# A change to a kernel

A Trainium2 kernel in raw Bass. Each change is traced through the code before it is run; then its result is given, and at the end why.

## The inputs

The reference program's inputs, by name, type and shape:

~~~text
x: float32 [64, 32, 256]
itok_B_1_198: int32 [64]
itok_B_0_6: int32 [64]
itok_Bx257_0_4111: int32 [64, 257]
itok_B_37_3939: int32 [64]
itok_B_0_3: int32 [64]
L0_cond_weights: float32 [200, 32, 32]
L0_ffn_W1: float32 [1024, 256]
L0_ffn_W2: float32 [256, 1024]
L0_ffn_W3: float32 [1024, 256]
L1_cond_W: float32 [256, 256]
L1_cond_A: float32 [8, 16, 256]
L1_cond_Bm: float32 [8, 256, 16]
L1_cond_scalings: float32 [8]
L1_ffn_gate: float32 [256, 32]
L1_ffn_gate_up_proj: float32 [32, 256, 192]
L1_ffn_down_proj: float32 [32, 96, 256]
L2_cond_Wq: float32 [256, 256]
L2_cond_Wk: float32 [128, 256]
L2_cond_Wv: float32 [128, 256]
L2_cond_Wo: float32 [256, 256]
L2_cond_q_norm_scale: float32 [32]
L2_cond_k_norm_scale: float32 [32]
L2_cond_k_blocks: float32 [4112, 4, 16, 32]
L2_cond_v_blocks: float32 [4112, 4, 16, 32]
L2_ffn_Wr: float32 [256, 1]
L2_ffn_br: float32 [1]
L2_ffn_W1: float32 [256, 1024]
L2_ffn_b1: float32 [1024]
L2_ffn_W2: float32 [1024, 256]
L2_ffn_b2: float32 [256]
L3_cond_W_base: float32 [256, 256]
L3_cond_Wt: float32 [256, 256]
L3_cond_A: float32 [4, 16, 256]
L3_cond_B_w: float32 [4, 256, 16]
L3_cond_Wp: float32 [256, 256]
L3_cond_scaling: float32 [4]
L3_ffn_gate_w: float32 [8, 256]
L3_ffn_w1: float32 [8, 352, 256]
L3_ffn_w2: float32 [8, 256, 176]
L3_ffn_shared_gate_up_w: float32 [1408, 256]
L3_ffn_shared_down_w: float32 [256, 704]
L3_ffn_shared_gate_w: float32 [1, 256]
~~~

## The kernel

This version passes the check below. Parts that the changes do not touch are left out, as marked.

~~~python
from contextlib import ExitStack
import numpy as np
import concourse.bass as bass
from concourse import mybir
ALU = mybir.AluOpType
ACT = mybir.ActivationFunctionType
F32 = mybir.dt.float32
BF16 = mybir.dt.bfloat16
FR = mybir.dt.float32r
I32 = mybir.dt.int32
X = mybir.AxisListType.X
P = 128
B, S, D = 64, 32, 256
T = B * S
KD = D // P
NT = T // P
CH = 512
NCH = T // CH
TPC = CH // P
BPT, BPC = P // S, CH // S
H0 = 1024
E1, K1, F1 = 32, 4, 96
E3, K3, F3, FS = 8, 2, 176, 704
R = 16
G, GS, HD = 4, 2, 32
BLOCK, WINDOW, NBLK, NROWS = 16, 128, 257, 4112
WB = WINDOW // BLOCK + S // BLOCK + 1
WK = WB * BLOCK
NEWB = S // BLOCK + 1
SEGS = NEWB * B
WG = 8
WGR = WG * WB
ROW = BLOCK * 2 * G * HD
KW = G * HD
SEL = 4
H2 = 1024
EPS = 1e-6
FAR = float(2 ** 17)
MASKED = -1e30
def pieces(total):
    return [min(P, total - a) for a in range(0, total, P)]
class Moe:
    def __init__(self, experts, chosen, shared, rank, total, step0, chunk0, acc0, piece0, split_down, high0):
        self.E, self.K, self.Z = experts, chosen, rank
        self.EW = experts + shared
        self.RW = self.EW + self.EW % 2
        self.shared = shared
        self.total = total
        self.widths = pieces(total)
        self.M = len(self.widths)
        self.step0, self.chunk0, self.acc0, self.piece0 = step0, chunk0, acc0, piece0
        self.split_down, self.high0 = split_down, high0
        self.links = 18 if shared else 16
M0 = H0 // P
SLOTS = 3
# ... lines 56 to 59 left out
TAIL_LINKS = 17
O_CREDIT = 16
MAGIC = 1.5 * 2 ** 23
TWO_PI_HI = 6.28125
TWO_PI_LO = float(2 * np.pi - 6.28125)
def constants():
# ... lines 66 to 72 left out
    seg_j, seg_b = np.repeat(np.arange(NEWB), B), np.tile(np.arange(B), NEWB)
    c = np.arange(WK)
    sel_t, sel_b = np.repeat(np.arange(TPC), BPT * SEL), np.tile(np.repeat(np.arange(BPT), SEL), TPC)
    def rows(x):
        return np.broadcast_to(np.asarray(x, np.float32).reshape(1, -1), (P, np.size(x)))
    late = {
# ... lines 79 to 87 left out
        "rank": rows(np.tile(np.arange(SEL), TPC * BPT)),
# ... lines 89 to 103 left out
    def sels(L, owner):
        x = np.zeros((P, L.M * P), np.float32)
        for j in range(3):
            x[j * L.EW + owner, np.arange(L.total)] = 1
        return x
# ... lines 109 to 115 left out
    def pack(d):
        at, out, o = {}, [], 0
        for name, x in d.items():
            x = np.asarray(x, np.float32).reshape(P, -1)
            at[name] = (o, x.shape[1])
            o += x.shape[1]
            out.append(x)
        return at, np.ascontiguousarray(np.concatenate(out, axis=1))
    return pack(late), pack(first), pack(cast)
class Chain:
    def __init__(self, eng, sem, base=0):
        self.eng, self.sem, self.base, self.n = eng, sem, base, 0
    def link(self, ins):
        self.n += 1
        ins.then_inc(self.sem, 1)
        self.eng.wait_ge(self.sem, self.base + self.n)
def build(nc, a):
    (late_at, _), (first_at, _), (cast_at, _) = constants()
    with ExitStack() as ctx:
        base = {}
        def sb(name, shape, dt=F32):
            base[name] = -(-nc.sbuf_base // 32) * 32
            return ctx.enter_context(nc.sbuf_tensor(name, shape, dt))
        def rounded(name, host, word, shape):
            assert word % 8 == 0
            return nc.alloc_sbuf_tensor_at(name, [P] + shape, FR, offset=base[host] + 4 * word).ap()
        def sem(name):
            return ctx.enter_context(nc.semaphore(name))
        ps = ctx.enter_context(nc.psum_tensor("ps", [P, 8, 512], F32))
        newblk = nc.dram_tensor("newblk", (SEGS, ROW), F32).ap()
        tab_d = nc.dram_tensor("tab_d", (B, WB), F32).ap()
        dest_d = nc.dram_tensor("dest_d", (B, NEWB * BLOCK), F32).ap()
        tok_d = nc.dram_tensor("tok_d", (B, S), I32).ap()
# ... lines 149 to 151 left out
        big = sb("big", [P, 2 * KD * N3 + L3.M * D])
        l1_gate = big[:, 0:KD * N1].rearrange("p (k n) -> p k n", k=KD)
        l1_up = big[:, KD * N1:2 * KD * N1].rearrange("p (k n) -> p k n", k=KD)
        l3_gate = big[:, 0:KD * N3].rearrange("p (k n) -> p k n", k=KD)
        l3_up = big[:, KD * N3:2 * KD * N3].rearrange("p (k n) -> p k n", k=KD)
        l3_down = big[:, 2 * KD * N3:].rearrange("p (m n) -> p m n", n=D)
        stage = big[:, 0:2 * ROW].rearrange("p (j n) -> p j n", j=2)
        rest = big[:, 2 * ROW:]
        early = sb("early", [P, 12288])
# ... lines 161 to 182 left out
        F = {n: mid[:, 3072 + o:3072 + o + w] for n, (o, w) in first_at.items()}
# ... lines 184 to 186 left out
        wqkv = mid[:, 0:1024].rearrange("p (k n) -> p k n", k=KD)
# ... lines 188 to 195 left out
        l1_gateh, l1_gatel = rounded("l1_gateh", "early", 0, [KD, N1]), rounded("l1_gatel", "big", 0, [KD, N1])
        l1_uph = [rounded("l1_uph0", "yT", 0, [N1]), rounded("l1_uph1", "mid", 0, [N1])]
        l1_upl = rounded("l1_upl", "big", KD * N1, [KD, N1])
        l3_gateh, l3_gatel = rounded("l3_gateh", "early", 0, [KD, N3]), rounded("l3_gatel", "big", 0, [KD, N3])
        l3_uph, l3_upl = rounded("l3_uph", "early", KD * N3, [KD, N3]), rounded("l3_upl", "big", KD * N3, [KD, N3])
        l3_down2 = [rounded("l3_downh", "mid", 0, [L3.M, D]), rounded("l3_downl", "big", 2 * KD * N3, [L3.M, D])]
        late = sb("late", [P, sum(w for _, w in late_at.values())])
        C = {n: late[:, o:o + w] for n, (o, w) in late_at.items()}
# ... lines 204 to 218 left out
        work = sb("work", [P, 2560])
        silu = work[:, 0:1536].rearrange("p (s n) -> p s n", s=SLOTS)
        hid = [work[:, 1536:2048], work[:, 2048:2560], mid[:, 4096:4608]]
        hidh = [rounded("hidh0", "work", 1536, [CH]), rounded("hidh1", "work", 2048, [CH]),
                rounded("hidh2", "mid", 4096, [CH])]
        hidh3 = hidh[0:2] + [rounded("hidh3", "yT", 1024, [CH])]
        hidl = rounded("hidl", "mid", 4608, [SLOTS, CH])
        prod = work[:, 2048:2560]
        wdiag = work[:, 0:2048].rearrange("p (i n) -> p i n", n=P)
        raw3 = work[:, 0:1280].rearrange("p (k n) -> p k n", k=KD)
        ycur = sb("ycur", [P, KD, CH])
        yhigh = rounded("yhigh", "ycur", 0, [KD, CH])
        ylow1 = rounded("ylow1", "mid", 3072, [KD, CH])
        ylow3 = rounded("ylow3", "yT", 0, [KD, CH])
        routerh = sb("routerh", [P, KD * L1.EW], FR)
        routerl = sb("routerl", [P, KD * L1.EW], FR)
# ... lines 235 to 247 left out
        awt = sb("awt", [P, KD, 64])
        wpb = sb("wpb", [64, D])
# ... lines 250 to 279 left out
        names = ("late cast x xrows cond w0 w2 small1 big1 down1 ints first small2 small2b l2w raw3 big3 sel3 kvt "
# ... lines 281 to 283 left out
                 "chain1 chain3 chain2 prep amask tabst tabld destst destld tokst tokld seggot segst rowps "
                 "rowsb trig angles fold folds foldg xs_ready qkv_ready squared ssq_ready root_ready v_ready "
                 "normed gained rot_ready roped qps_ready qsb_ready scattered ropesteps qklinks "
                 "curidx curidx2 gold0 gold1 gnew0 gnew1 shuf0 shuf1 kt_ps kt_sb qbd_ready s_ps nb_ready p_ready rr_ready pn_ready "
                 "pt_ps pt_sb o_ps o_sb qzero ytok_ps ytok_sb ldiag_ready lrow_ps lex_ready lexe_ready "
                 "pick_ready fx_ps fx_sb pwt_ps pwt_sb h_ps h_sb outl_ps outl_sb fin_ready fint_ps fint_sb s_out "
                 "stdlinks mlinks qkv_end passed ylow_ready hfull_ready hhigh_ready w0h w0l downh1 w1h w1l w3h w3l wqkv gu_done routed3 rowused masked keys").split()
        s = {n: sem(n) for n in names}
        def split_matmul(out, weights, rows, start, stop):
            (wh, wl), (xh, xl) = weights, rows
            for n, (w, x) in enumerate(((wh, xh), (wh, xl), (wl, xh))):
                last = nc.tensor.matmul(out, w, x, start=start and n == 0,
                                        stop=stop and n == 2)
            return last
        def pe_gate_up(m, w, gate, up, ylow=ylow1):
            cols = slice(m * P, m * P + w)
            for bank, weights in ((m % 2, gate), (2 + m % 2, up)):
                for k in range(KD):
                    last = split_matmul(ps[0:w, bank, :], [x[:, cols] for x in weights[k]],
                                        (yhigh[:, k, :], ylow[:, k, :]), k == 0, k == KD - 1)
            last.then_inc(s["gu_ready"], 1)
        def pe_down(pe, m, w, down, split, step, last_m, high=hidh):
            pe.wait_ge(s["hid_ready"], step + m + 1)
            for d in range(KD):
                cols = slice(d * P, (d + 1) * P)
                if not split:
                    last = nc.tensor.matmul(ps[:, 6 + d, :], down[0:w, m, cols], hid[m % SLOTS][0:w, :],
                                            start=(m == 0), stop=(m == last_m))
                else:
                    last = split_matmul(ps[:, 6 + d, :], [x[0:w, m, cols] for x in down],
                                        (high[m % SLOTS][0:w, :], hidl[0:w, m % SLOTS, :]), m == 0, m == last_m)
            if m == last_m:
                last.then_inc(s["acc_ready"], 1)
        def act_high(act, m, w, step, high=hidh):
            act.wait_ge(s["hfull_ready"], step + m + 1)
            nc.scalar.activation(high[m % SLOTS][0:w, :], silu[0:w, m % SLOTS, :], ACT.Copy)\
                .then_inc(s["hhigh_ready"], 1)
        def dve_low(dve, m, w, step, high=hidh):
            dve.wait_ge(s["hhigh_ready"], step + m + 1)
            nc.vector.tensor_tensor(hidl[0:w, m % SLOTS, :], silu[0:w, m % SLOTS, :], high[m % SLOTS][0:w, :],
                                    ALU.subtract).then_inc(s["hid_ready"], 1)
        def act_silu(act, m, w, step):
            act.wait_ge(s["gu_ready"], step + m + 1)
            nc.scalar.activation(silu[0:w, m % SLOTS, :], ps[0:w, m % 2, :], ACT.Silu).then_inc(s["silu_ready"], 1)
        def dve_residual(dve, tc, acc0):
            dve.wait_ge(s["acc_ready"], tc + acc0 + 1)
            for d in range(KD):
                cols = xT[:, d, bass.ds(tc * CH, CH)]
                last = nc.vector.tensor_tensor(cols, ps[:, 6 + d, :], cols, ALU.add)
            last.then_inc(s["acc_used"], 1)
# ... lines 334 to 356 left out
            def spread(m):
                w = L.widths[m]
                nc.tensor.matmul(ps[0:w, 4 + m % 2, :], selb[0:3 * L.EW, m * P:m * P + w], partsT[0:3 * L.EW, :],
                                 start=True, stop=True).then_inc(s["w_ready"], 1)
# ... lines 361 to 385 left out
        def moe_act(act, L, tc):
            step, n = tc * L.M + L.step0, tc + L.chunk0
            act.wait_ge(s["y_ready"], n + 1)
            for d in range(KD):
                last = nc.scalar.activation(yhigh[:, d, :], ps[:, 2 + d, :], ACT.Copy)
            last.then_inc(s["ycur_ready"], 1)
            act.wait_ge(s["shifted"], n + 1)
            last = nc.scalar.activation(rt[1][:, 0:TPC * L.E], rt[0][:, 0:TPC * L.E], ACT.Exp)
            if L.shared:
                last = nc.scalar.activation(rcol[:, 3, :], rcol[:, 4, :], ACT.Exp, scale=-1.0)
            last.then_inc(s["exp_ready"], 1)
            act_silu(act, 0, L.widths[0], step)
            act_silu(act, 1, L.widths[1], step)
            act.wait_ge(s["partsT_ready"], n + 1)
            nc.scalar.activation(partsT[0:3 * L.EW, :], ps[:, 5, :].bitcast(BF16)[0:3 * L.EW, 0:CH],
                                 ACT.Copy).then_inc(s["partsT_used"], 1)
            for m in range(2, L.M):
                if L.split_down:
                    for h in range(0 if m == 2 else m - 1, m):
                        act_high(act, h, L.widths[h], tc * L.M + L.high0, hidh3)
                act_silu(act, m, L.widths[m], step)
            if L.split_down:
                act_high(act, L.M - 1, L.widths[-1], tc * L.M + L.high0, hidh3)
        def moe_dve(dve, L, li, tc, chain_sem):
# ... lines 410 to 422 left out
            E, EW = L.E, L.EW
            flat = TPC * E
            def tiles(x, e=E):
                return x[:, 0:TPC * e].rearrange("p (t e) -> p t e", t=TPC)
            def over(col, e=E):
                return col.broadcast_to([P, TPC, e])
# ... lines 429 to 431 left out
            nc.vector.sem_inc(s["passed"], 1)
# ... lines 433 to 474 left out
                    nc.vector.tensor_tensor(row, row, ps[0:w, 4 + m % 2, :], ALU.mult).then_inc(s["hfull_ready"], 1)
# ... lines 476 to 480 left out
        SC = 1.0 / 16.0
        block = ctx.enter_context(nc.Block())
        TURNED = 16 * 2 * BPT
        @block.sync
        def _(sp):
            nc.sync.sem_inc(s["shuf1"], TURNED)
# ... lines 487 to 510 left out
            sp.dma_start(rest[0:B, 4402:4450], dest_d).then_inc(s["destld"], 16)
            sp.wait_ge(s["tokst"], 1)
            sp.dma_start(tok_d, rest[0:B, 4450:4482].bitcast(I32)).then_inc(s["tokld"], 16)
            sp.wait_ge(s["tokld"], 16)
            with nc.allow_non_contiguous_dma(reason="2048 words"):
                sp.dma_start(tok_i[:, :], tok_d.rearrange("(i b) t -> (b t) i", b=BPT)).then_inc(s["tokld"], 16)
            sp.wait_ge(s["seggot"], 32)
            sp.dma_start(newblk[0:P, :], stage[:, 0, :]).then_inc(s["segst"], 16)
            sp.dma_start(newblk[P:SEGS, :], stage[0:B, 1, :]).then_inc(s["segst"], 16)
            sp.wait_ge(s["segst"], 32)
            sp.wait_ge(s["tokst"], 1)
            sp.dma_start(l1_gate, a["gate1"]).then_inc(s["big1"], 16)
            sp.dma_start(l1_up, a["up1"]).then_inc(s["big1"], 16)
            sp.wait_ge(s["acc_used"], NCH)
            sp.dma_start(l1_down, a["down1"]).then_inc(s["down1"], 16)
            sp.wait_ge(s["acc_used"], 2 * NCH)
            sp.dma_start(mid[:, 0:1024], a["l2w"][:, 0:1024]).then_inc(s["wqkv"], 16)
            k0 = first_at["key"][0]
            assert first_at["keyless"][0] == k0 + WK
            sp.dma_start(zm[:, 0:2 * WK], a["first"][:, k0:k0 + 2 * WK]).then_inc(s["keys"], 16)
            sp.dma_start(mid[:, 1024:5632], a["l2w"][:, 1024:5632]).then_inc(s["l2w"], 16)
            sp.dma_start(big[:, 0:2 * KD * N3], a["gu3"]).then_inc(s["big3"], 16)
            sp.wait_ge(s["masked"], 1)
            with sp.Fori(0, NCH) as tc:
                for t in range(TPC):
                    slot = t % 2
                    sp.wait_ge(s["gnew0" if slot == 0 else "gnew1"], (tc * 2 + t // 2 + 1) * 16)
                    nc.sync.sem_inc(s["passed"], 1)
                    sp.wait_ge(s["o_ps"], tc * BPC + (O_CREDIT - BPC + BPT * (t + 1)))
                    for q in range(BPT):
                        for h, (i0, i1) in enumerate(((0, 6), (6, WB))):
                            sp.dma_start(kv2[t][0:(i1 - i0) * BLOCK, h, q, :],
                                         kvw[slot * 64 + q * WB + i0:slot * 64 + q * WB + i1, :, :])\
                                .then_inc(s["shuf0" if slot == 0 else "shuf1"], 16)
            sp.wait_ge(s["acc_used"], 3 * NCH)
            sp.dma_start(raw3, a["raw3"]).then_inc(s["raw3"], 16)
            sp.dma_start(l3_down, a["down3"]).then_inc(s["big3"], 16)
            with sp.Fori(0, NCH) as tc:
                sp.wait_ge(s["acc_used"], tc + 3 * NCH + 1)
                sp.dma_start(a["out"][:, :, bass.ds(tc * CH, CH)], xT[:, :, bass.ds(tc * CH, CH)])\
                    .then_inc(s["s_out"], 16)
            sp.wait_ge(s["s_out"], 16 * NCH)
        @block.gpsimd
        def _(pool):
            def gather(out, src, idx, signal, **kw):
                nc.gpsimd.indirect_dma_start(
                    out=out, out_offset=None, in_=src, in_offset=bass.IndirectOffsetOnAxis(ap=idx, axis=0), **kw
                ).then_inc(signal, 16)
            nc.gpsimd.memset(work[:, 0:2048], 0.0).then_inc(s["wzero"], 1)
            pool.wait_ge(s["condx"], 1)
            for i in range(NT):
                gather(wrows[:, i, :], a["cond_w"], cond_x[:, i:i + 1], s["wrows"])
            o1, o2 = cast_at["identb"][0], cast_at["sel1"][0]
            pool.dma_start(identb[:, :], a["cast"][:, o1:o1 + P]).then_inc(s["castb"], 16)
            pool.dma_start(tselb[:, :, :], a["cast"][:, o1 + P:o2].rearrange("p (q n) -> p q n", q=BPT))\
                .then_inc(s["castb"], 16)
            pool.dma_start(selb[:, :], a["cast"][:, o2:o2 + L1.M * P]).then_inc(s["castb"], 16)
            pool.wait_ge(s["condidx"], 1)
            gather(stage[:, 0, :], a["cache"], seg_i[:, 0:1], s["seggot"])
            gather(stage[0:B, 1, :], a["cache"], seg_i[0:B, 1:2], s["seggot"])
            pool.wait_ge(s["segst"], 32)
            pool.wait_ge(s["tokld"], 32)
            for c in range(NCH):
                pool.wait_ge(s["roped"], c + 1)
                pool.wait_ge(s["v_ready"], c + 1)
                for t in range(TPC):
                    i = c * TPC + t
# ... lines 578 to 580 left out
                    ).then_inc(s["scattered"], 16)
                pool.wait_ge(s["scattered"], (c + 1) * (16 * TPC))
            pool.wait_ge(s["scattered"], 16 * NT)
            pool.wait_ge(s["qkv_end"], 1)
            nc.gpsimd.memset(Qbd, 0.0).then_inc(s["qzero"], 1)
            pool.wait_ge(s["qzero"], 1)
            o3 = cast_at["sel3"][0]
            pool.dma_start(selb[:, 0:L3.M * P], a["cast"][:, o3:o3 + L3.M * P]).then_inc(s["sel3"], 16)
            def old_blocks(t):
                slot = t % 2
                gather(early[slot * 64:slot * 64 + BPT * WB, 0:ROW], a["cache"], cur_i[0:BPT * WB, 4 + t:5 + t],
                       s["gold0" if slot == 0 else "gold1"])
            def new_blocks(tc, t):
                slot = t % 2
                pool.wait_ge(s["gold0" if slot == 0 else "gold1"], (tc * 2 + t // 2 + 1) * 16)
                nc.gpsimd.sem_inc(s["passed"], 1)
                gather(early[slot * 64:slot * 64 + BPT * WB, 0:ROW], newblk, cur_i[0:BPT * WB, 8 + t:9 + t],
                       s["gnew0" if slot == 0 else "gnew1"], bounds_check=SEGS - 1, oob_is_err=False)
            with pool.Fori(0, NCH) as tc:
                nc.gpsimd.tensor_copy(cur_i[0:BPT * WB, 4:8], win_i[:, bass.ds(tc * TPC, TPC)])
                nc.gpsimd.tensor_copy(cur_i[0:BPT * WB, 8:12], new_i[:, bass.ds(tc * TPC, TPC)])\
                    .then_inc(s["curidx2"], 1)
                pool.wait_ge(s["curidx2"], tc + 1)
                nc.gpsimd.sem_inc(s["passed"], 1)
                for t in range(TPC):
                    if t >= 1:
                        new_blocks(tc, t - 1)
                        pool.wait_ge(s["shuf0" if t % 2 == 0 else "shuf1"],
                                     (tc * 2 + t // 2) * TURNED + (TURNED if t % 2 else 0))
                        nc.gpsimd.sem_inc(s["passed"], 1)
                    old_blocks(t)
                new_blocks(tc, TPC - 1)
                pool.wait_ge(s["shuf0"], (tc * 2 + 2) * TURNED)
                pool.wait_ge(s["gnew1"], (tc * 2 + 2) * 16)
                nc.gpsimd.sem_inc(s["passed"], 1)
        @block.scalar
        def _(act):
            act.wait_ge(s["folds"], 1)
            nc.scalar.activation(sinb[:], sinb[:], ACT.Sin)
            nc.scalar.activation(cosb[:], cosb[:], ACT.Sin).then_inc(s["trig"], 1)
            for g in range(0, 8, 2):
                act.wait_ge(s["y0"], g + 1)
# ... lines 623 to 625 left out
            act.wait_ge(s["w0"], 16)
            nc.scalar.activation(l0_high, early[:, 0:4096], ACT.Copy).then_inc(s["w0h"], 1)
            act.wait_ge(s["had"], 1)
            nc.scalar.activation(l0_down2[0], ps[:, 0:4, :].rearrange("p c (m n) -> p (c m) n", n=D), ACT.Copy).then_inc(s["down0"], 1)
            with act.Fori(0, NCH) as tc:
                act.wait_ge(s["gu_done"], tc + 1)
                nc.scalar.activation(yhigh, yT[:, :, bass.ds(tc * CH, CH)], ACT.Copy).then_inc(s["ycur_ready"], 1)
                for m in range(M0 + 1):
                    if m >= 1:
                        act_high(act, m - 1, P, tc * M0)
                    if m < M0:
                        act_silu(act, m, P, tc * M0)
            act.wait_ge(s["acc_used"], NCH)
            act.wait_ge(s["big1"], 32)
            act.wait_ge(s["tokst"], 1)
            for k in range(KD):
                nc.scalar.activation(l1_gateh[:, k, :], l1_gate[:, k, :], ACT.Copy).then_inc(s["w1h"], 1)
                nc.scalar.activation(l1_uph[k], l1_up[:, k, :], ACT.Copy).then_inc(s["w1h"], 1)
            with act.Fori(0, NCH) as tc:
                moe_act(act, L1, tc)
            def rows_in(c):
                nc.scalar.activation(ycur[:, :, :], xT[:, :, c * CH:(c + 1) * CH], ACT.Copy).then_inc(s["xs_ready"], 1)
            def queries_out(c):
                act.wait_ge(s["qps_ready"], c + 1)
                nc.scalar.activation(qT[:, :, c * CH:(c + 1) * CH], ps[:, 4:6, :], ACT.Copy)\
                    .then_inc(s["qsb_ready"], 1)
            act.wait_ge(s["acc_used"], 2 * NCH)
            rows_in(0)
            for c in range(NCH):
# ... lines 655 to 657 left out
                if c >= 2:
                    act.wait_ge(s["scattered"], (c - 1) * (16 * TPC))
                nc.scalar.activation(kvrow[c % 2][:, :, KW:2 * KW], ps[:, 0:4, 384:512], ACT.Copy)\
                    .then_inc(s["v_ready"], 1)
                if c + 1 < NCH:
                    rows_in(c + 1)
                if c >= 1:
                    queries_out(c - 1)
                act.wait_ge(s["ssq_ready"], c + 1)
                nc.scalar.activation(kcol[:, 0, :], kcol[:, 1, :], ACT.Sqrt).then_inc(s["root_ready"], 1)
            queries_out(NCH - 1)
            act.wait_ge(s["qsb_ready"], NCH)
            nc.scalar.activation(rcol[:, 3, :], rcol[:, 1, :], ACT.Copy).then_inc(s["qkv_end"], 1)
            act.wait_ge(s["masked"], 1)
            def keys_out(tc, n):
                act.wait_ge(s["kt_ps"], tc * BPC + (n + 1))
                nc.scalar.activation(KTs[:, n % 2, :], ps[:, n % 2, 0:WK], ACT.Copy).then_inc(s["kt_sb"], 1)
            def exponentials(tc, n):
                act.wait_ge(s["nb_ready"], tc * BPC + (n + 1))
                for h in range(2):
                    last = nc.scalar.activation(Pex[:, n % 2, h, :], ps[:, 2 + n % 2, h * WK:(h + 1) * WK], ACT.Exp,
                                                bias=acol[:, 1, n % 2, h:h + 1], scale=SC,
                                                accum_out=acol[:, 2, n % 2, h:h + 1])
                last.then_inc(s["p_ready"], 1)
            def probs_out(tc, n):
                act.wait_ge(s["pt_ps"], tc * BPC + (n + 1))
                nc.scalar.activation(PTs[0:96, n % 2, 0, :], ps[0:96, 4 + n % 2, 0:256], ACT.Copy)
                nc.scalar.activation(PTs[0:80, n % 2, 1, :], ps[0:80, 4 + n % 2, 256:512], ACT.Copy)\
                    .then_inc(s["pt_sb"], 1)
            with act.Fori(0, NCH) as tc:
# ... lines 688 to 702 left out
                act.wait_ge(s["pwt_ps"], tc + 1)
                nc.scalar.activation(pwT[0:64, :], ps[0:64, 4, :], ACT.Copy).then_inc(s["pwt_sb"], 1)
                act.wait_ge(s["h_ps"], tc + 1)
                for m in range(H2 // P):
                    last = nc.scalar.activation(hT2[:, m, :], ps[:, 5, m * 64:(m + 1) * 64], ACT.Gelu,
                                                bias=b21[:, m:m + 1])
                last.then_inc(s["h_sb"], 1)
                act.wait_ge(s["outl_ps"], tc + 1)
                nc.scalar.activation(outl[0:64, :], ps[0:64, 0, 0:256], ACT.Copy).then_inc(s["outl_sb"], 1)
            act.wait_ge(s["fin_ready"], 1)
            nc.scalar.activation(awt[:, :, :], ps[:, 0, 0:128].rearrange("p (k n) -> p k n", k=KD), ACT.Copy)
            nc.scalar.activation(wpb[:, :], ps[0:64, 1, 0:256], ACT.Copy).then_inc(s["fint_sb"], 1)
            act.wait_ge(s["acc_used"], 3 * NCH)
            act.wait_ge(s["big3"], 16)
            for k in range(KD):
                nc.scalar.activation(l3_gateh[:, k, :], l3_gate[:, k, :], ACT.Copy).then_inc(s["w3h"], 1)
                nc.scalar.activation(l3_uph[:, k, :], l3_up[:, k, :], ACT.Copy).then_inc(s["w3h"], 1)
            act.wait_ge(s["big3"], 32)
            nc.scalar.activation(l3_down2[0], l3_down, ACT.Copy).then_inc(s["w3h"], 1)
            with act.Fori(0, NCH) as tc:
                moe_act(act, L3, tc)
        @block.vector
        def _(dve):
            ch = Chain(dve, s["chain1"])
# ... lines 727 to 785 left out
            nc.vector.sem_inc(s["rowused"], 1)
# ... lines 787 to 798 left out
            def over_o(x):
                return x.unsqueeze(1).broadcast_to([P, BLOCK, B])
# ... lines 801 to 833 left out
            nc.vector.tensor_tensor(l0_low, early[:, 0:4096], l0_high, ALU.subtract).then_inc(s["w0l"], 1)
# ... lines 835 to 838 left out
            WR = BPT * WB
# ... lines 840 to 854 left out
            ch.link(nc.vector.tensor_reduce(eqt[0:B, 0:S], toks, X, ALU.add))
            nc.vector.tensor_copy(rest[0:B, 4450:4482].bitcast(I32), eqt[0:B, 0:S]).then_inc(s["tokst"], 1)
            dve.wait_ge(s["small1"], 80)
            ch.link(nc.vector.tensor_copy(adapt_f, adapt_i))
# ... lines 859 to 862 left out
            with dve.Fori(0, NCH) as tc:
                dve.wait_ge(s["ycur_ready"], tc + 1)
                nc.vector.tensor_tensor(ylow1, yT[:, :, bass.ds(tc * CH, CH)], yhigh, ALU.subtract).then_inc(s["ylow_ready"], 1)
                for m in range(M0):
                    dve.wait_ge(s["silu_ready"], tc * M0 + (m + 1))
                    nc.vector.tensor_tensor(silu[:, m % SLOTS, :], silu[:, m % SLOTS, :], ps[:, 2 + m % 2, :], ALU.mult)\
                        .then_inc(s["hfull_ready"], 1)
                    dve_low(dve, m, P, tc * M0)
                dve_residual(dve, tc, 0)
            router = small1[:, :, D + P:]
            high, low = (x[:, 0:KD * E1].rearrange("p (k e) -> p k e", k=KD) for x in (routerh, routerl))
            ch.link(nc.vector.tensor_copy(high, router))
            nc.vector.tensor_tensor(low, router, high, ALU.subtract).then_inc(s["w1l"], 1)
            for k in range(KD):
                dve.wait_ge(s["w1h"], 2 * k + 1)
                nc.vector.tensor_tensor(l1_gatel[:, k, :], l1_gate[:, k, :], l1_gateh[:, k, :],
                                        ALU.subtract).then_inc(s["w1l"], 1)
                dve.wait_ge(s["w1h"], 2 * k + 2)
                nc.vector.tensor_tensor(l1_upl[:, k, :], l1_up[:, k, :], l1_uph[k],
                                        ALU.subtract).then_inc(s["w1l"], 1)
            with dve.Fori(0, NCH) as tc:
                moe_dve(dve, L1, 0, tc, s["stdlinks"])
                dve_residual(dve, tc, L1.acc0)
            dve.wait_ge(s["trig"], 1)
            dve.wait_ge(s["small2"], 80)
            nc.vector.tensor_scalar(gain[:, :], gain[:, :], 1.0, None, ALU.add).then_inc(s["gained"], 1)
            dve.wait_ge(s["gained"], 1)
            NH = G * GS + G
# ... lines 891 to 908 left out
                def trig(table):
                    return table[:, c * TPC:(c + 1) * TPC, :].unsqueeze(2).broadcast_to([P, TPC, NH, HD // 2])
                def temp(x):
                    return x.rearrange("p (t h d) -> p t h d", t=TPC, d=HD // 2)
# ... lines 913 to 934 left out
            def per_tile(x):
                return x[:, 0:NT].unsqueeze(2).broadcast_to([P, NT, WK])
            def per_key(x):
                return x.unsqueeze(1).broadcast_to([P, NT, WK])
# ... lines 939 to 947 left out
            def block_diagonals(tc, n):
                if n >= 4:
                    dve.wait_ge(s["s_ps"], tc * BPC + (n - 2))
                q = Qbd[:, (n // 2) % 2, :, :].rearrange("p b (g h t) -> p b g h t", g=G, h=GS)
                for g in range(G):
                    rows = slice(g * HD, (g + 1) * HD)
                    src = qT[rows, :, bass.ds(tc * CH + n * S, 2 * S)].rearrange("p h (b t) -> p b h t", b=2)
                    last = nc.vector.tensor_copy(q[rows, :, g, :, :], src)
                last.then_inc(s["qbd_ready"], 2)
            def normalise(tc, n):
                dve.wait_ge(s["rr_ready"], tc * BPC + (n + 1))
                for h in range(2):
                    last = nc.vector.tensor_scalar(Pn[:, n % 2, h, :], Pex[:, n % 2, h, :],
                                                   acol[:, 3, n % 2, h:h + 1], None, ALU.mult)
                last.then_inc(s["pn_ready"], 1)
            def maxima(tc, n):
                dve.wait_ge(s["s_ps"], tc * BPC + (n + 1))
                nc.vector.tensor_reduce(acol[:, 0, n % 2, :],
                                        ps[:, 2 + n % 2, 0:2 * WK].rearrange("p (h c) -> p h c", h=2), X, ALU.max)\
                    .then_inc(s["mlinks"], 1)
                dve.wait_ge(s["mlinks"], tc * BPC + (n + 1))
                nc.vector.tensor_scalar(acol[:, 1, n % 2, :], acol[:, 0, n % 2, :], -SC, None, ALU.mult)\
                    .then_inc(s["nb_ready"], 1)
            def sums(tc, n):
                dve.wait_ge(s["p_ready"], tc * BPC + (n + 1))
                nc.vector.reciprocal(acol[:, 3, n % 2, :], acol[:, 2, n % 2, :]).then_inc(s["rr_ready"], 1)
            def values_out(tc, n):
                dve.wait_ge(s["o_ps"], tc * BPC + (O_CREDIT + n + 1))
                nc.vector.tensor_copy(oT[:, :, n * S:(n + 1) * S],
                                      ps[:, 6 + n % 2, 0:GS * S].rearrange("p (h t) -> p h t", h=GS))\
                    .then_inc(s["o_sb"], 1)
            dve.wait_ge(s["qzero"], 1)
            with dve.Fori(0, NCH) as tc:
# ... lines 981 to 996 left out
                def r3(x):
                    return x[:, 0:P].rearrange("p (t e) -> p t e", t=TPC)
                def const(x):
                    return x.unsqueeze(1).broadcast_to([P, TPC, S])
                def over(x, n=S):
                    return x.unsqueeze(2).broadcast_to([P, TPC, n])
# ... lines 1003 to 1005 left out
                nc.vector.sem_inc(s["passed"], 1)
# ... lines 1007 to 1017 left out
                ch.link(nc.vector.tensor_tensor(r3(rt[4]), r3(rt[3]), const(C["before"]), ALU.mult))
                ch.link(nc.vector.tensor_tensor(r3(rt[3]), r3(rt[4]), r3(rt[2]), ALU.add))
                ch.link(nc.vector.tensor_reduce(lcol[:, 3, :], r3(rt[3]), X, ALU.add))
                NP = TPC * BPT * SEL
# ... lines 1022 to 1034 left out
                dve_residual(dve, tc, 2 * NCH)
            router = small3[:, :, D:]
            high, low = (x[:, 0:KD * L3.RW].rearrange("p (k e) -> p k e", k=KD) for x in (routerh, routerl))
            nc.vector.tensor_copy(high, router).then_inc(s["routed3"], 1)
            dve.wait_ge(s["routed3"], 1)
            nc.vector.tensor_tensor(low, router, high, ALU.subtract).then_inc(s["w3l"], 1)
            split = [x for k in range(KD) for x in ((l3_gatel[:, k, :], l3_gate[:, k, :], l3_gateh[:, k, :]),
                                                    (l3_upl[:, k, :], l3_up[:, k, :], l3_uph[:, k, :]))]
            for i, (low, full, high) in enumerate(split + [(l3_down2[1], l3_down, l3_down2[0])]):
                dve.wait_ge(s["w3h"], i + 1)
                nc.vector.tensor_tensor(low, full, high, ALU.subtract).then_inc(s["w3l"], 1)
            with dve.Fori(0, NCH) as tc:
                moe_dve(dve, L3, 1, tc, s["chain3"])
                dve_residual(dve, tc, L3.acc0)
        @block.tensor
        def _(pe):
            nc.tensor.sem_inc(s["o_ps"], O_CREDIT)
            pe.wait_ge(s["rowps"], 1)
            nc.tensor.matmul(ps[:, 7, 0:256], C["ones"][0:B, :], diag4[0:B, :, :], start=True, stop=True)\
                .then_inc(s["rowsb"], 1)
            pe.wait_ge(s["rowused"], 1)
            pe.wait_ge(s["xrows"], 16)
            pe.wait_ge(s["wdiag"], 1)
# ... lines 1058 to 1070 left out
            nc.tensor.sem_inc(s["gu_done"], 1)
# ... lines 1072 to 1078 left out
                        nc.tensor.sem_inc(s["gu_done"], 1)
# ... lines 1080 to 1088 left out
            with pe.Fori(0, NCH) as tc:
                moe_pe(pe, L1, tc, small1[:, :, 0:D], small1[:, :, D:D + P], b1s,
                       [(l1_gateh[:, k, :], l1_gatel[:, k, :]) for k in range(KD)],
                       [(l1_uph[k], l1_upl[:, k, :]) for k in range(KD)], l1_down)
            pe.wait_ge(s["wqkv"], 16)
            def projections(c):
                pe.wait_ge(s["xs_ready"], c + 1)
                if c >= 1:
                    pe.wait_ge(s["qklinks"], (c - 1) * 6 + 3)
                for t in range(TPC):
                    for k in range(KD):
                        last = nc.tensor.matmul(ps[:, t, :], ycur[:, k, t * P:(t + 1) * P], wqkv[:, k, :],
                                                start=(k == 0), stop=(k == KD - 1))
                last.then_inc(s["qkv_ready"], 1)
            def queries(c):
                pe.wait_ge(s["roped"], c + 1)
                for t in range(TPC):
                    for h in range(GS):
                        last = nc.tensor.transpose(
                            ps[:, 4 + h, t * P:(t + 1) * P],
                            qkn[c % 2].rearrange("p (t n) -> p t n", t=TPC)[:, t, h * P:(h + 1) * P], ident)
                last.then_inc(s["qps_ready"], 1)
            projections(0)
            for c in range(NCH):
                if c + 1 < NCH:
                    projections(c + 1)
                queries(c)
            pe.wait_ge(s["qsb_ready"], NCH)
            pe.wait_ge(s["l2w"], 16)
            pe.wait_ge(s["masked"], 1)
            def keys(tc, n):
                t, q = n // BPT, n % BPT
                if q == 0:
                    pe.wait_ge(s["shuf0" if t % 2 == 0 else "shuf1"], (tc * 2 + t // 2 + 1) * TURNED + (TURNED if t % 2 else 0))
                nc.tensor.transpose(ps[:, n % 2, 0:96], kv2[t][0:96, 0, q, 0:KW], ident[0:96, 0:96])
                nc.tensor.transpose(ps[:, n % 2, 96:WK], kv2[t][0:80, 1, q, 0:KW], ident[0:80, 0:80])\
                    .then_inc(s["kt_ps"], 1)
            def scores(tc, n):
                pe.wait_ge(s["kt_sb"], tc * BPC + (n + 1))
                pe.wait_ge(s["qbd_ready"], tc * BPC + (n + 1))
                for h in range(2):
                    out = ps[:, 2 + n % 2, h * WK:(h + 1) * WK]
                    nc.tensor.matmul(out, Qbd[:, (n // 2) % 2, n % 2, h * P:(h + 1) * P], KTs[:, n % 2, :], start=True, stop=False)
                    last = nc.tensor.matmul(out, tselb[:, n % BPT, :],
                                            maskb[:, bass.ds(tc * (TPC * WK) + (n // BPT) * WK, WK)],
                                            start=False, stop=True)
                last.then_inc(s["s_ps"], 1)
            def probs(tc, n):
                pe.wait_ge(s["pn_ready"], tc * BPC + (n + 1))
                bank = ps[:, 4 + n % 2, :]
                for h in range(2):
                    nc.tensor.transpose(bank[0:96, h * P:(h + 1) * P], Pn[:, n % 2, h, 0:96], ident)
                for h in range(2):
                    last = nc.tensor.transpose(bank[0:80, 256 + h * P:256 + (h + 1) * P], Pn[:, n % 2, h, 96:WK],
                                               ident)
                last.then_inc(s["pt_ps"], 1)
            def values(tc, n):
                t, q = n // BPT, n % BPT
                pe.wait_ge(s["pt_sb"], tc * BPC + (n + 1))
                if n >= 2:
                    pe.wait_ge(s["o_sb"], tc * BPC + (n - 1))
                for g in range(G):
                    for h, r in ((0, 96), (1, 80)):
                        last = nc.tensor.matmul(ps[g * HD:(g + 1) * HD, 6 + n % 2, 0:GS * S],
                                                kv2[t][0:r, h, q, KW + g * HD:KW + (g + 1) * HD],
                                                PTs[0:r, n % 2, h, g * GS * S:(g + 1) * GS * S],
                                                start=(h == 0), stop=(h == 1))
                last.then_inc(s["o_ps"], 1)
            with pe.Fori(0, NCH) as tc:
# ... lines 1158 to 1181 left out
                NP = TPC * BPT * SEL
# ... lines 1183 to 1202 left out
                pe.wait_ge(s["pwt_sb"], tc + 1)
                for d in range(KD):
                    last = nc.tensor.matmul(ps[:, 6 + d, :], outl[0:NP, d * P:(d + 1) * P], pwT[0:NP, :],
                                            start=False, stop=True)
                last.then_inc(s["acc_ready"], 1)
                pe.wait_ge(s["acc_used"], tc + 2 * NCH + 1)
            pe.wait_ge(s["raw3"], 16)
            aT, wt, bn, wpT = raw3[:, :, 0:64], raw3[:, :, 64:320], raw3[:, :, 320:384], raw3[:, :, 384:640]
            for i in range(KD):
                for k in range(KD):
                    nc.tensor.matmul(ps[:, 0, i * 64:(i + 1) * 64], wt[:, k, i * P:(i + 1) * P], aT[:, k, :],
                                     start=(k == 0), stop=(k == KD - 1))
            for k in range(KD):
                last = nc.tensor.matmul(ps[0:64, 1, 0:D], bn[:, k, :], wpT[:, k, :], start=(k == 0),
                                        stop=(k == KD - 1))
            last.then_inc(s["fin_ready"], 1)
            pe.wait_ge(s["fint_sb"], 1)
            pe.wait_ge(s["w3l"], 2 + 2 * KD)
            pe.wait_ge(s["sel3"], 16)
            with pe.Fori(0, NCH) as tc:
                moe_pe(pe, L3, tc, small3[:, :, 0:D], awt, wpb,
                       [(l3_gateh[:, k, :], l3_gatel[:, k, :]) for k in range(KD)],
                       [(l3_uph[:, k, :], l3_upl[:, k, :]) for k in range(KD)], l3_down2)
def kernel(**inputs):
# ... lines 1227 to 1231 left out
    def fold(w):
        return w.reshape(KD, P, -1).transpose(1, 0, 2)
    def tokens(x):
        return _np.repeat(x, S).reshape(NT, P).T
# ... lines 1236 to 1242 left out
    down3 = _np.concatenate([v["L3_ffn_w2"].transpose(0, 2, 1).reshape(E3 * F3, D), v["L3_ffn_shared_down_w"].T,
                             _np.zeros((L3.M * P - N3, D), _np.float32)])
    scal1 = _np.repeat(v["L1_cond_scalings"], R)
    scal3 = _np.tile(_np.repeat(v["L3_cond_scaling"], R), 2)
# ... lines 1247 to 1249 left out
    arrays = {
        "cond": tokens(v["itok_B_1_198"]),
        "kv": _np.concatenate([tokens(kvlen), _np.tile(kvlen, 2)[:, None]], axis=1),
# ... lines 1253 to 1285 left out
    arrays["gain"] = _np.broadcast_to(_np.concatenate([_np.tile(arrays.pop("gq"), G * GS),
                                                       _np.tile(arrays.pop("gk"), G)])[None], (P, 384))
    nc = _bacc.Bacc("TRN2", target_bir_lowering=False, num_devices=1)
    sent, a = {}, {}
    for name, x in arrays.items():
        x = _np.ascontiguousarray(x)
        sent[f"in_{name}"] = x
        a[name] = nc.dram_tensor(f"in_{name}", x.shape, _mybir.dt.from_np(x.dtype), kind="ExternalInput").ap()
    a["out"] = nc.dram_tensor("out_x", (P, KD, T), _mybir.dt.float32, kind="ExternalOutput").ap()
# ... lines 1295 to 1299 left out
~~~

## The check

Each version is built for the chip and then run in the instruction-level simulator with its race detector on. The run must end, and the outputs must be finite and agree with the reference within bounds. A version can fail by a data race, a semaphore race, a deadlock, NaN or inf, wrong values, a read of memory that it has not written, or a refusal by the build. The simulator fills memory that was never written with NaN and refuses most reads of bytes that still belong to an earlier tile.

## Change 1, to the kernel above

~~~diff
--- before.py
+++ after.py
@@ -225,7 +225,7 @@
         hidl = rounded("hidl", "mid", 4608, [SLOTS, CH])
         prod = work[:, 2048:2560]
         wdiag = work[:, 0:2048].rearrange("p (i n) -> p i n", n=P)
-        raw3 = work[:, 0:1280].rearrange("p (k n) -> p k n", k=KD)
+        raw3 = early[:, ROW:ROW + 1280].rearrange("p (k n) -> p k n", k=KD)
         ycur = sb("ycur", [P, KD, CH])
         yhigh = rounded("yhigh", "ycur", 0, [KD, CH])
         ylow1 = rounded("ylow1", "mid", 3072, [KD, CH])
@@ -287,7 +287,7 @@
                  "curidx curidx2 gold0 gold1 gnew0 gnew1 shuf0 shuf1 kt_ps kt_sb qbd_ready s_ps nb_ready p_ready rr_ready pn_ready "
                  "pt_ps pt_sb o_ps o_sb qzero ytok_ps ytok_sb ldiag_ready lrow_ps lex_ready lexe_ready "
                  "pick_ready fx_ps fx_sb pwt_ps pwt_sb h_ps h_sb outl_ps outl_sb fin_ready fint_ps fint_sb s_out "
-                 "stdlinks mlinks qkv_end passed ylow_ready hfull_ready hhigh_ready w0h w0l downh1 w1h w1l w3h w3l wqkv gu_done routed3 rowused masked keys").split()
+                 "stdlinks mlinks qkv_end passed ylow_ready hfull_ready hhigh_ready w0h w0l downh1 w1h w1l w3h w3l wqkv gu_done routed3 rowused masked keys poolhigh down3").split()
         s = {n: sem(n) for n in names}
         def split_matmul(out, weights, rows, start, stop):
             (wh, wl), (xh, xl) = weights, rows
@@ -525,6 +525,7 @@
             sp.dma_start(l1_down, a["down1"]).then_inc(s["down1"], 16)
             sp.wait_ge(s["acc_used"], 2 * NCH)
             sp.dma_start(mid[:, 0:1024], a["l2w"][:, 0:1024]).then_inc(s["wqkv"], 16)
+            sp.dma_start(raw3, a["raw3"]).then_inc(s["raw3"], 16)
             k0 = first_at["key"][0]
             assert first_at["keyless"][0] == k0 + WK
             sp.dma_start(zm[:, 0:2 * WK], a["first"][:, k0:k0 + 2 * WK]).then_inc(s["keys"], 16)
@@ -542,9 +543,8 @@
                             sp.dma_start(kv2[t][0:(i1 - i0) * BLOCK, h, q, :],
                                          kvw[slot * 64 + q * WB + i0:slot * 64 + q * WB + i1, :, :])\
                                 .then_inc(s["shuf0" if slot == 0 else "shuf1"], 16)
-            sp.wait_ge(s["acc_used"], 3 * NCH)
-            sp.dma_start(raw3, a["raw3"]).then_inc(s["raw3"], 16)
-            sp.dma_start(l3_down, a["down3"]).then_inc(s["big3"], 16)
+            sp.wait_ge(s["o_ps"], O_CREDIT + B)
+            sp.dma_start(l3_down, a["down3"]).then_inc(s["down3"], 16)
             with sp.Fori(0, NCH) as tc:
                 sp.wait_ge(s["acc_used"], tc + 3 * NCH + 1)
                 sp.dma_start(a["out"][:, :, bass.ds(tc * CH, CH)], xT[:, :, bass.ds(tc * CH, CH)])\
@@ -568,6 +568,11 @@
             pool.wait_ge(s["condidx"], 1)
             gather(stage[:, 0, :], a["cache"], seg_i[:, 0:1], s["seggot"])
             gather(stage[0:B, 1, :], a["cache"], seg_i[0:B, 1:2], s["seggot"])
+            pool.wait_ge(s["big1"], 32)
+            pool.wait_ge(s["tokst"], 1)
+            nc.gpsimd.tensor_copy(l1_uph[1], l1_up[:, 1, :]).then_inc(s["poolhigh"], 1)
+            pool.wait_ge(s["poolhigh"], 1)
+            nc.gpsimd.tensor_tensor(l1_upl[:, 1, :], l1_up[:, 1, :], l1_uph[1], ALU.subtract).then_inc(s["w1l"], 1)
             pool.wait_ge(s["segst"], 32)
             pool.wait_ge(s["tokld"], 32)
             for c in range(NCH):
@@ -613,6 +618,16 @@
                 pool.wait_ge(s["shuf0"], (tc * 2 + 2) * TURNED)
                 pool.wait_ge(s["gnew1"], (tc * 2 + 2) * 16)
                 nc.gpsimd.sem_inc(s["passed"], 1)
+            pool.wait_ge(s["big3"], 16)
+            pool.wait_ge(s["shuf1"], (2 * NCH + 1) * TURNED)
+            pool.wait_ge(s["shuf0"], 2 * NCH * TURNED)
+            for i, (low, full, high) in enumerate(((l3_gatel[:, 0, :], l3_gate[:, 0, :], l3_gateh[:, 0, :]),
+                                                   (l3_gatel[:, 1, :], l3_gate[:, 1, :], l3_gateh[:, 1, :]),
+                                                   (l3_upl[:, 0, :], l3_up[:, 0, :], l3_uph[:, 0, :]))):
+                pool.wait_ge(s["o_ps"], O_CREDIT + B - BPC + BPT * (2 if i == 2 else 1))
+                nc.gpsimd.tensor_copy(high, full).then_inc(s["poolhigh"], 1)
+                pool.wait_ge(s["poolhigh"], i + 2)
+                nc.gpsimd.tensor_tensor(low, full, high, ALU.subtract).then_inc(s["w3l"], 1)
         @block.scalar
         def _(act):
             act.wait_ge(s["folds"], 1)
@@ -638,9 +653,9 @@
             act.wait_ge(s["acc_used"], NCH)
             act.wait_ge(s["big1"], 32)
             act.wait_ge(s["tokst"], 1)
-            for k in range(KD):
-                nc.scalar.activation(l1_gateh[:, k, :], l1_gate[:, k, :], ACT.Copy).then_inc(s["w1h"], 1)
-                nc.scalar.activation(l1_uph[k], l1_up[:, k, :], ACT.Copy).then_inc(s["w1h"], 1)
+            nc.scalar.activation(l1_gateh[:, 0, :], l1_gate[:, 0, :], ACT.Copy).then_inc(s["w1h"], 1)
+            nc.scalar.activation(l1_uph[0], l1_up[:, 0, :], ACT.Copy).then_inc(s["w1h"], 1)
+            nc.scalar.activation(l1_gateh[:, 1, :], l1_gate[:, 1, :], ACT.Copy).then_inc(s["w1h"], 1)
             with act.Fori(0, NCH) as tc:
                 moe_act(act, L1, tc)
             def rows_in(c):
@@ -661,6 +676,10 @@
                     .then_inc(s["v_ready"], 1)
                 if c + 1 < NCH:
                     rows_in(c + 1)
+                if c == 0:
+                    act.wait_ge(s["fin_ready"], 1)
+                    nc.scalar.activation(awt[:, :, :], ps[:, 6, 0:128].rearrange("p (k n) -> p k n", k=KD), ACT.Copy)
+                    nc.scalar.activation(wpb[:, :], ps[0:64, 7, 0:256], ACT.Copy).then_inc(s["fint_sb"], 1)
                 if c >= 1:
                     queries_out(c - 1)
                 act.wait_ge(s["ssq_ready"], c + 1)
@@ -709,15 +728,10 @@
                 last.then_inc(s["h_sb"], 1)
                 act.wait_ge(s["outl_ps"], tc + 1)
                 nc.scalar.activation(outl[0:64, :], ps[0:64, 0, 0:256], ACT.Copy).then_inc(s["outl_sb"], 1)
-            act.wait_ge(s["fin_ready"], 1)
-            nc.scalar.activation(awt[:, :, :], ps[:, 0, 0:128].rearrange("p (k n) -> p k n", k=KD), ACT.Copy)
-            nc.scalar.activation(wpb[:, :], ps[0:64, 1, 0:256], ACT.Copy).then_inc(s["fint_sb"], 1)
             act.wait_ge(s["acc_used"], 3 * NCH)
             act.wait_ge(s["big3"], 16)
-            for k in range(KD):
-                nc.scalar.activation(l3_gateh[:, k, :], l3_gate[:, k, :], ACT.Copy).then_inc(s["w3h"], 1)
-                nc.scalar.activation(l3_uph[:, k, :], l3_up[:, k, :], ACT.Copy).then_inc(s["w3h"], 1)
-            act.wait_ge(s["big3"], 32)
+            nc.scalar.activation(l3_uph[:, 1, :], l3_up[:, 1, :], ACT.Copy).then_inc(s["w3h"], 1)
+            act.wait_ge(s["down3"], 16)
             nc.scalar.activation(l3_down2[0], l3_down, ACT.Copy).then_inc(s["w3h"], 1)
             with act.Fori(0, NCH) as tc:
                 moe_act(act, L3, tc)
@@ -873,13 +887,11 @@
             high, low = (x[:, 0:KD * E1].rearrange("p (k e) -> p k e", k=KD) for x in (routerh, routerl))
             ch.link(nc.vector.tensor_copy(high, router))
             nc.vector.tensor_tensor(low, router, high, ALU.subtract).then_inc(s["w1l"], 1)
-            for k in range(KD):
-                dve.wait_ge(s["w1h"], 2 * k + 1)
-                nc.vector.tensor_tensor(l1_gatel[:, k, :], l1_gate[:, k, :], l1_gateh[:, k, :],
-                                        ALU.subtract).then_inc(s["w1l"], 1)
-                dve.wait_ge(s["w1h"], 2 * k + 2)
-                nc.vector.tensor_tensor(l1_upl[:, k, :], l1_up[:, k, :], l1_uph[k],
-                                        ALU.subtract).then_inc(s["w1l"], 1)
+            for i, (low, full, high) in enumerate(((l1_gatel[:, 0, :], l1_gate[:, 0, :], l1_gateh[:, 0, :]),
+                                                   (l1_upl[:, 0, :], l1_up[:, 0, :], l1_uph[0]),
+                                                   (l1_gatel[:, 1, :], l1_gate[:, 1, :], l1_gateh[:, 1, :]))):
+                dve.wait_ge(s["w1h"], i + 1)
+                nc.vector.tensor_tensor(low, full, high, ALU.subtract).then_inc(s["w1l"], 1)
             with dve.Fori(0, NCH) as tc:
                 moe_dve(dve, L1, 0, tc, s["stdlinks"])
                 dve_residual(dve, tc, L1.acc0)
@@ -1038,9 +1050,8 @@
             nc.vector.tensor_copy(high, router).then_inc(s["routed3"], 1)
             dve.wait_ge(s["routed3"], 1)
             nc.vector.tensor_tensor(low, router, high, ALU.subtract).then_inc(s["w3l"], 1)
-            split = [x for k in range(KD) for x in ((l3_gatel[:, k, :], l3_gate[:, k, :], l3_gateh[:, k, :]),
-                                                    (l3_upl[:, k, :], l3_up[:, k, :], l3_uph[:, k, :]))]
-            for i, (low, full, high) in enumerate(split + [(l3_down2[1], l3_down, l3_down2[0])]):
+            for i, (low, full, high) in enumerate(((l3_upl[:, 1, :], l3_up[:, 1, :], l3_uph[:, 1, :]),
+                                                   (l3_down2[1], l3_down, l3_down2[0]))):
                 dve.wait_ge(s["w3h"], i + 1)
                 nc.vector.tensor_tensor(low, full, high, ALU.subtract).then_inc(s["w3l"], 1)
             with dve.Fori(0, NCH) as tc:
@@ -1109,11 +1120,22 @@
                             qkn[c % 2].rearrange("p (t n) -> p t n", t=TPC)[:, t, h * P:(h + 1) * P], ident)
                 last.then_inc(s["qps_ready"], 1)
             projections(0)
+            pe.wait_ge(s["raw3"], 16)
+            aT, wt, bn, wpT = raw3[:, :, 0:64], raw3[:, :, 64:320], raw3[:, :, 320:384], raw3[:, :, 384:640]
+            for i in range(KD):
+                for k in range(KD):
+                    nc.tensor.matmul(ps[:, 6, i * 64:(i + 1) * 64], wt[:, k, i * P:(i + 1) * P], aT[:, k, :],
+                                     start=(k == 0), stop=(k == KD - 1))
+            for k in range(KD):
+                last = nc.tensor.matmul(ps[0:64, 7, 0:D], bn[:, k, :], wpT[:, k, :], start=(k == 0),
+                                        stop=(k == KD - 1))
+            last.then_inc(s["fin_ready"], 1)
             for c in range(NCH):
                 if c + 1 < NCH:
                     projections(c + 1)
                 queries(c)
             pe.wait_ge(s["qsb_ready"], NCH)
+            pe.wait_ge(s["fint_sb"], 1)
             pe.wait_ge(s["l2w"], 16)
             pe.wait_ge(s["masked"], 1)
             def keys(tc, n):
@@ -1206,17 +1228,6 @@
                                             start=False, stop=True)
                 last.then_inc(s["acc_ready"], 1)
                 pe.wait_ge(s["acc_used"], tc + 2 * NCH + 1)
-            pe.wait_ge(s["raw3"], 16)
-            aT, wt, bn, wpT = raw3[:, :, 0:64], raw3[:, :, 64:320], raw3[:, :, 320:384], raw3[:, :, 384:640]
-            for i in range(KD):
-                for k in range(KD):
-                    nc.tensor.matmul(ps[:, 0, i * 64:(i + 1) * 64], wt[:, k, i * P:(i + 1) * P], aT[:, k, :],
-                                     start=(k == 0), stop=(k == KD - 1))
-            for k in range(KD):
-                last = nc.tensor.matmul(ps[0:64, 1, 0:D], bn[:, k, :], wpT[:, k, :], start=(k == 0),
-                                        stop=(k == KD - 1))
-            last.then_inc(s["fin_ready"], 1)
-            pe.wait_ge(s["fint_sb"], 1)
             pe.wait_ge(s["w3l"], 2 + 2 * KD)
             pe.wait_ge(s["sel3"], 16)
             with pe.Fori(0, NCH) as tc:
~~~

### Trace

1. The diff, in order.
- `raw3` moves from `work[:, 0:1280]` to `early[:, ROW:ROW + 1280]`.
- Semaphores `poolhigh` and `down3` are added.
- SP loads `raw3` right after the wait for `acc_used` 2*NCH. It loads `l3_down` after `o_ps >= O_CREDIT + B`, signalling `down3`.
- Pool, early: makes `l1_uph[1]` (mid) and `l1_upl[:, 1]` (big), raising `w1l`.
- Pool, after its attention loop: makes high and low for gate 0, gate 1 and up 0 of L3 (early, big), raising `w3l`.
- ACT: three L1 high parts; `awt`/`wpb` copied at c == 0 from banks 6 and 7; one L3 gate/up high part plus down.
- DVE: three L1 low parts and two L3 low parts.
- PE: the `raw3` products move behind `projections(0)`, to banks 6 and 7; the `fint_sb` wait moves ahead of attention.

2. Sizes. T = 2048, NCH = 4, TPC = 4, BPT = 4, BPC = 16, B = 64, ROW = 16*2*4*32 = 4096. `down3` has E3*F3 = 1408 routed rows plus FS = 704 shared rows, padded with `L3.M * P - N3`, so N3 = 2112 and M = 17. KD*N3 = 4224. N1 is 32*96 = 3072 by the same form.

3. Counts. `w3l`: router 1, Pool 3, DVE 2, total 6; PE waits for 2 + 2*KD = 6. `w1l`: router 1, DVE 3, Pool 1, total 5, the same total as before. `w1h` is 3 with DVE waits 1, 2, 3. `w3h` is 2 with waits 1, 2. `poolhigh`: 1 in the L1 part, then 2, 3, 4 against waits `i + 2` = 2, 3, 4. `big3` now ends at 16, and both printed waits ask 16. The PE wait on `w1l` is left out; a full-count wait would be met.

4. Can the early Pool wait for `big1` lock up? Pool has already issued both `seggot` gathers. SP needs `seggot` 32, `segst` 32 and `tokst` 1, then issues the two `big1` loads. No printed step on that path needs Pool again, and the L1 copy is followed by Pool's old wait for `segst`. Closed by the order of the SP lines.

5. Is `l1_uph[1]` at mid words 0:3072 free that early? ACT formerly wrote it after `acc_used >= NCH`. In the layer 0 loop the printed mid users are `ylow1` at 3072:4096, `hidh` at 4096:4608, and `hidl` at 4608:6144. None is below 3072. The names of lines 161 to 195 are left out, so a layer 0 operand there cannot be excluded, nor is one shown. The next printed writer, `wqkv` at 0:1024, follows `acc_used` 2*NCH.

6. Pool operands. All are SBUF tensors, so the Trainium skill's rule that GpSimd cannot reach PSUM is respected. Each subtract reads a high part written on the same partitions and waits for `poolhigh` first. The in-place low over full has the same start and pattern.

7. The moved `raw3` products. SP writes early 4096:5376 after `acc_used` 2*NCH, when PE has finished with `l1_gateh` (0:6144). PE waits for `raw3` 16. Banks 6 and 7 were last read by `dve_residual` of L1. PE reaches the products only behind `xs_ready`, which ACT raises after `acc_used` 2*NCH. Projections use banks 0 to 3 and queries 4 and 5. ACT copies out after `fin_ready`, and PE waits for `fint_sb` before attention values write 6 and 7. ACT's `fin_ready` wait at c == 0 comes after `rows_in(1)`, so PE and ACT do not block each other. Closed.

8. Attention against `raw3` in early. The first `kv2` write needs a gather, and Pool gathers only after `qkv_end`, behind ACT's copy at c == 0. That copy needs all the products. Closed.

9. The `l3_down` load. It writes big 8448:12800 once `o_ps` reaches 80, the last `values` of the last chunk. Work after that uses `oT`, `hT2`, `outl`, `pwT` and `rt`. Their places are left out, so whether any sits in the tail of big is unknown.

10. Pool's L3 high parts, in words of early:
- `l3_gateh[:, 0]`: 0:2112.
- `l3_gateh[:, 1]`: 2112:4224.
- `l3_uph[:, 0]`: 4224:6336.

The gather buffer is 0:4096. Its readers are the SP shuffle DMAs. `shuf0` totals 4*2*TURNED and `shuf1` one TURNED more, and both are waited in full. That part closes.

11. Which `kv2` tile lies above 4096? Each `kv2[t]` has dims h (2), q (4) and 2*KW = 128, so 1024 words; four need 4096. The definition is left out. The staged waits fit a run beginning at ROW: gate 1 spills 128 words past 4096 and waits for one tile's values. On that layout `kv2[0]` is 4096:5120, `kv2[1]` 5120:6144 and `kv2[2]` 6144:7168.

12. Does `BPT * (2 if i == 2 else 1)` cover up 0? First, the thresholds: i = 0 and 1 wait for 16 + 64 - 16 + 4 = 68, which is n = 0..3 of the last chunk, tile 0. For i = 2 it is 72, which is n = 0..7, tiles 0 and 1. Up 0 ends at 6336, 192 words beyond 6144. In `kv2[2]` those words are h = 0, q = 0 (all 128) and the K half of q = 1. `values(3, 8)` reads `kv2[2][0:96, 0, 0, KW + ...]` and raises `o_ps` to 73 only afterwards.

13. Does another wait order them? The full `shuf0` wait orders only the DMA writes into `kv2[2]`, not PE's reads. `poolhigh` 3 is Pool's own. SP's `o_ps` waits for the last chunk stop at 48 + 16 = 64. Nothing printed makes Pool wait for n = 8. The write of up 0 and the reads by `values(3, 8)` are therefore unordered on the contiguous layout; if Pool lands first the values would also be wrong.

14. Remaining places. ACT's `l3_uph[:, 1]` at 6336:8448 still follows `acc_used` 3*NCH. The low parts on Pool write big 0:6336, which nothing printed shares with attention.

15. Forecast. The first expected fault is the SBUF race between Pool's up 0 copy and PE's reads of the third `kv2` tile, 192 words past what `o_ps` 72 covers. It rests on the inferred placement of `kv2`. The early writes of steps 5 and 9 add lesser risk of the same kind. Counts and wait cycles appear sound.

Verdict before the run: it fails with a data race (chance of passing: 36 in 100).

### Result

The version passed the check.

## Why change 1 passed

A near version failed with a data race:

~~~text
RaceCondition: Single-core race (core 0)
READ(big) without proper synchronization with prior op WRITE(big) that updates big3 to 16, but this READ only waited on big3 >= 0. The prior op is SDMA packets on HWDGE queue of SP (qSPDynamicHW) engines 0,1,2,3,4,5,6,7,8,9,10,11,12,13,14,15 (#36 on engine 0).
Prior Instruction I-123 :  SP DMACopy out=[dt.float32@big_set:[[12800, 128], [1, 8448]]] in=[dt.float32@in_gu3_set:[[8448, 128], [1, 8448]]] queue=qSPDynamicHW mode=Copy oob_is_err=True cce_op=AluOpType.bypass single_packet=False ant_dge_precooked=True  update:S[big3]+=16
[cut]
~~~

From that version to this one:

~~~diff
--- before.py
+++ after.py
@@ -730,4 +730,5 @@
                 nc.scalar.activation(outl[0:64, :], ps[0:64, 0, 0:256], ACT.Copy).then_inc(s["outl_sb"], 1)
             act.wait_ge(s["acc_used"], 3 * NCH)
+            act.wait_ge(s["big3"], 16)
             nc.scalar.activation(l3_uph[:, 1, :], l3_up[:, 1, :], ACT.Copy).then_inc(s["w3h"], 1)
             act.wait_ge(s["down3"], 16)
~~~

Two places could break. The first is the reuse of `early` by Pool. `KW = G * HD` is 128, so a `kv2` tile holds 2 × 4 × 256 = 2048 words. After the 4096-word gather buffer in `early = sb("early", [P, 12288])`, tile 0 is likely 4096:6144 and tile 1 6144:8192. Gate 1 ends at 4224 and waits for `o_ps` 68, tile 0's values. Up 0 ends at 6336 and waits for 72, tiles 0 and 1. Both writes follow the reads.

The second is the load of `a["gu3"]` into `big`. ACT still reads `l3_up[:, 1, :]`. Its wait for `acc_used` 3*NCH proves that attention ended, but no printed attention step waits for `big3`. Pool's own wait does not hold ACT. The line that orders ACT is `act.wait_ge(s["big3"], 16)`.

The near version lacks only that line. Its message names the 8448-word DMA into `big` and a read that waited for `big3 >= 0`; the reader is cut off but is likely this ACT copy. The deciding rule comes from the Trainium skill's DMA page: only the full semaphore count shows that data has landed, and completion is not FIFO per issuing engine.

On a chip. No chip run of this version is shown, and a pass in the simulator leaves that open.

The trace in hindsight. Step 11 went wrong: "each `kv2[t]` has dims h (2), q (4) and 2*KW = 128, so 1024 words". Step 2 already had G = 4 and HD = 32, so KW is 128, 2*KW is 256, and a tile has 2048 words. With the right size, the thresholds in step 12 stand but the conclusions of steps 12 and 13 fall: up 0 spills 192 words into tile 1, which `o_ps` 72 covers. The race named in step 15 is not in the passing version.

Step 3 only counted the `big3` waits, and step 14 justified ACT's copy by `acc_used` alone, without asking what showed that its source had landed. The printed wait for 16 was the line to name. Steps 5 and 9 ended open; the run reported no race there.

To carry over. When a buffer is reused in stages behind partial counts, compute each tile's size from the constants and check that each count covers the tiles that the new write reaches. When work is split between engines, check that each engine still reading a DMA's destination is itself ordered after that DMA's full count.
